# A change to a kernel

A Trainium2 kernel in raw Bass. Each change is traced through the code before it is run; then its result is given, and at the end why.

## The inputs

From the reference program:

~~~python
kernel_name = 'mk_seq_postln_d2_jaxref_r8_9af5e7'
~~~

The reference program's inputs, by name, type and shape:

~~~text
L0_attn_x: float32 [8, 256, 128]
L0_attn_Wq: float32 [128, 128]
L0_attn_Wk: float32 [128, 128]
L0_attn_Wv: float32 [128, 128]
L0_attn_Wo: float32 [128, 128]
L0_ffn_base_W: float32 [128, 128]
L0_ffn_base_b: float32 [128]
L0_ffn_shared_A: float32 [16, 128]
L0_ffn_shared_B: float32 [128, 16]
L0_ffn_routed_A: float32 [6, 16, 128]
L0_ffn_routed_B: float32 [6, 128, 16]
L0_ffn_router_W: float32 [6, 128]
L0_ffn_router_b: float32 [6]
L1_attn_w_qkv: float32 [384, 128]
L1_attn_w_conv1: float32 [128]
L1_ffn_w_gate: float32 [352, 128]
L1_ffn_w_up: float32 [352, 128]
L1_ffn_w_down: float32 [128, 352]
~~~

## The kernel

This version passes the check below. Parts that the changes do not touch are left out, as marked.

~~~python
from contextlib import ExitStack
import concourse.bass as bass
from concourse import mybir
F32 = mybir.dt.float32
I32 = mybir.dt.int32
ALU = mybir.AluOpType
ACT = mybir.ActivationFunctionType
AX_X = mybir.AxisListType.X
P = 128
MM = 512
FP4_BLOCK = 16
FP4_TOP = 6.0
MAGIC = float(2 ** 22)
MAGIC_FLOOR = 1.25 * MAGIC
TIE_DOWN = 1.0 - 2.0 ** -22
LN_EPS = 1e-5
def seq_layers(nc: bass.Bass, x_in, Wq, Wk, Wv, Wo, base_W, base_b, shared_A, shared_B, routed_A, routed_B,
               router_W, router_b, w_qkv, w_conv1, w_gate, w_up, w_down, out):
    B, S, D = x_in.shape
    TB = S // P
    NT = B * TB
    HEADS = 16
    HD = D // HEADS
    E, R, _ = routed_A.shape
    ER = E * R
    INNER = w_gate.shape[0]
    NB_X = D // FP4_BLOCK
    NB_H = INNER // FP4_BLOCK
    CH = [P, P, INNER - 2 * P]
    HALF_B, HALF_T = B // 2, NT // 2
    HALVES = 2
# ... lines 32 to 37 stand in the diff
            return ctx.enter_context(nc.sbuf_tensor(name, shape, dt))
        def sem(name):
            return ctx.enter_context(nc.semaphore(name))
        psum = ctx.enter_context(nc.psum_tensor("psum", [P, 8, MM], F32))
        bank = [psum[:, i, :] for i in range(8)]
        ident = sb("ident", [P, P])
        cent = sb("cent", [P, P])
# ... lines 45 to 52 left out
        wgu = sb("wgu", [P, 6, D]); wdn = sb("wdn", [P, INNER])
        wqT = sb("wqT", [P, D]); wkT = sb("wkT", [P, D]); woC = sb("woC", [P, D])
        weff = sb("weff", [P, D]); wsbC = sb("wsbC", [R, D])
# ... lines 56 to 62 stand in the diff
        attn = sb("attn", [P, B, D]); av_T = sb("av_T", [P, B, D]); mix = sb("mix", [P, B, D])
        junk = sb("junk", [P, 2 * QT, D])
        ss = sb("ss", [P, 4, NT]); var = sb("var", [P, 4, NT])
        rs = sb("rs", [P, 4, NT]); minus_half = sb("minus_half", [P, NT])
        lg = sb("lg", [P, NT, E]); lmax = sb("lmax", [P, NT]); le = sb("le", [P, NT, E]); ld_ = sb("ldiff", [P, NT, E])
        beat = sb("beat", [P, NT, E, E - 1]); rank = sb("rank", [P, NT, E]); top = sb("top", [P, NT, E])
        lsum = sb("lsum", [P, NT]); tsum = sb("tsum", [P, NT]); den = sb("den", [P, NT]); rden = sb("rden", [P, NT])
        gatew = sb("gatew", [P, NT, E]); hw = sb("hw", [P, NT, ER]); hwT = sb("hwT", [ER + 1, NT, P])
        agent = sb("agent", [P, NT]); agx = sb("agx", [P, HALVES, HALF_B]); krow = sb("krow", [HALF_B, HALVES, D]); kmax = sb("kmax", [HALF_B, HALVES])
        ksum = sb("ksum", [HALF_B, HALVES]); krec = sb("krec", [HALF_B, HALVES]); kprob = sb("kprob", [HALF_B, HALVES, D]); kT = sb("kT", [P, HALVES, HALF_B])
# ... lines 73 to 110 stand in the diff
        def _(sp):
            for k in range(HALVES):
                b0 = k * HALF_B
                sp.dma_start(x0[:, k * HALF_T:(k + 1) * HALF_T, :].rearrange("p (b j) d -> p b j d", j=TB),
                             tok(x_in)[:, b0:b0 + HALF_B]).then_inc(s[f"ld_x{k}"], 16)
                if k == 0:
                    for i, w in enumerate((w_gate, w_up)):
                        sp.dma_start(wgu[:, 3 * i:3 * i + 2, :],
                                     w[0:2 * P, :].rearrange("(c p) d -> p c d", p=P)).then_inc(s["ld_gate"], 16)
                        sp.dma_start(wgu[0:CH[2], 3 * i + 2, :], w[2 * P:INNER, :]).then_inc(s["ld_gate"], 16)
            sp.dma_start(wbase[:, :], base_W).then_inc(s["ld_ffn"], 16)
            sp.dma_start(wsa[:, :], shared_A).then_inc(s["ld_ffn"], 16)
            sp.dma_start(wsb[:, :], shared_B).then_inc(s["ld_ffn"], 16)
            sp.dma_start(wra[0:ER, :], routed_A.rearrange("e r i -> (e r) i")).then_inc(s["ld_ffn"], 16)
            sp.dma_start(wra[ER:ER + E, :], router_W).then_inc(s["ld_ffn"], 16)
            sp.dma_start(wrb[:, 0:ER].rearrange("o (e r) -> o e r", e=E), routed_B.rearrange("e o r -> o e r")).then_inc(s["ld_ffn"], 16)
            sp.dma_start(wrb[:, ER:ER + 1], base_b.rearrange("(o a) -> o a", a=1)).then_inc(s["ld_ffn"], 16)
# ... lines 128 to 138 stand in the diff
            pool.wait_ge(s["ident_z"], 1)
            pool.affine_select(out=ident[:, :], in_=ident[:, :], compare_op=ALU.not_equal, fill=1.0, base=0,
                               pattern=[[-1, P]], channel_multiplier=1).then_inc(s["ident"], 1)
            pool.wait_ge(s["ident"], 1)
            pool.tensor_scalar(cent[:, :], ident[:, :], 1.0, -1.0 / D, ALU.mult, ALU.add).then_inc(s["cent"], 1)
            pool.wait_ge(s["cent"], 1)
            pool.memset(wgu[CH[2]:P, 2:6:3, :], 0.0).then_inc(s["pads"], 1)
# ... lines 146 to 153 left out
            pool.dma_start(rbias[:, :], router_b.rearrange("(a e) -> a e", a=1).to_broadcast([P, E])).then_inc(s["ld_rb"], 16)
            pool.memset(minus_half[:, :], -0.5).then_inc(s["half"], 1)
# ... lines 156 to 158 left out
            def blocks(ap):
                return ap.rearrange("p (b k) -> p b k", k=FP4_BLOCK)
            def fp4_value(q, scale, dst, done):
                pool.tensor_tensor(blocks(dst), blocks(q), scale.unsqueeze(2).to_broadcast([P, scale.shape[1], FP4_BLOCK]),
                                   ALU.mult).then_inc(s[done], 1)
# ... lines 164 to 167 left out
            def inverse_root(layer, t0, n, squares, count):
                v = var[:, layer, t0:t0 + n]
                variances[0] += 1
                pool.wait_ge(s[squares], count)
                pool.tensor_scalar(v, ss[:, layer, t0:t0 + n], 1.0 / D, LN_EPS, ALU.mult, ALU.add).then_inc(s["var"], 1)
                pool.wait_ge(s["var"], variances[0])
                pool.tensor_tensor(rs[:, layer, t0:t0 + n], v, minus_half[:, 0:n], ALU.pow).then_inc(s["rs"], 1)
            inverse_root(0, 0, HALF_T, "ss1", 2)
            inverse_root(0, HALF_T, HALF_T, "ss1", 4)
            inverse_root(1, 0, HALF_T, "ss2", 2)
            inverse_root(1, HALF_T, HALF_T, "ss2", 4)
# ... lines 179 to 214 stand in the diff
                return b[:, n * w:(n + 1) * w]
            def transposes(b, src, q):
                for i in range(QT):
                    m = pe.transpose(cols(b, i), src[:, q * QT + i, :], ident[:, :])
                return m
            def attn_weights():
                pe.wait_ge(s["ident"], 1)
# ... lines 222 to 224 left out
                pe.wait_ge(s["cent"], 1)
                pe.matmul(cols(bank[7], 2), wo[:, :], cent[:, :], start=True, stop=True).then_inc(s["w1_ps"], 1)
            def keep_warm(where, spare):
                for _ in range(WARM_PRODUCTS[where]):
                    pe.matmul(spare[:, 0:P], ident[:, :], ident[:, :], start=True, stop=True)
# ... lines 230 to 236 left out
            def x0_transposes(q):
                if q == 0:
                    pe.wait_ge(s["ident"], 1)
                if q >= 2:
                    pe.wait_ge(s["x0T_sb"], q - 1)
                transposes(bank[2 + q % 2], x0, q).then_inc(s["x0T_ps"], 1)
# ... lines 243 to 284 left out
            def x1_transposes(k):
                for q in (2 * k, 2 * k + 1):
# ... lines 287 to 291 left out
                    transposes(bank[q % 2], x1, q).then_inc(s["x1T_ps"], 1)
# ... lines 293 to 323 left out
            def agent_weights():
# ... lines 325 to 328 left out
                pe.matmul(bank[5][:, 2 * D:3 * D], wqkv[:, 2, :], cent[:, :], start=True, stop=True).then_inc(s["w3_ps"], 1)
            def gate_up_weights():
                pe.wait_ge(s["wgu_q"], 1)
                pe.wait_ge(s["hwT_sb"], 4)
                for c in range(6):
                    n = CH[c % 3]
                    m = pe.transpose(bank[c // 3][:, (c % 3) * P:(c % 3) * P + n], w_q[0:n, c * D:(c + 1) * D], ident[0:n, 0:n])
# ... lines 336 to 343 stand in the diff
                return range(k * HALF_T, (k + 1) * HALF_T)
            def agent_sums(k):
                pe.wait_ge(s["agent"], k + 1)
                pe.wait_ge(s["x2"], k + 1)
                pe.wait_ge(s["x2_act"], k + 1)
# ... lines 349 to 355 left out
            def key_column(k):
                pe.wait_ge(s["kprob"], k + 1)
                pe.transpose(chain_bank[k][:, 0:HALF_B], kprob[:, k, :], ident[0:HALF_B, 0:HALF_B]).then_inc(s["kT_ps"], 1)
# ... lines 359 to 368 left out
            def score_columns(k):
# ... lines 370 to 372 left out
                m.then_inc(s["sT_ps"], 1)
            def token_sums(k):
                pe.wait_ge(s["sT"], k + 1)
                for t in of(k):
                    b = t // TB % HALF_B
                    m = pe.matmul(chain_bank[k][:, b:b + 1], x2[:, t, :], sT[:, k, t % TB, b:b + 1], start=(t % TB == 0), stop=(t % TB == TB - 1))
                m.then_inc(s["ux_ps"], 1)
            def values(k):
                pe.wait_ge(s["ux"], k + 1)
# ... lines 382 to 431 stand in the diff
            grams(0)
            x0_transposes(0)
            x0_transposes(1)
# ... lines 435 to 471 left out
            keep_warm("score rows A", bank[6])
            score_columns(0)
            token_sums(0)
            key_column(1)
# ... lines 476 to 506 stand in the diff
                act.dma_start(d[:, :], w).then_inc(s["ld_attn"], 16)
            def copy(o, i, done):
                act.activation(o, i, ACT.Copy).then_inc(s[done], 1)
            def flat(t, lo, n):
                return t[:, lo:lo + n, :].rearrange("p t d -> p (t d)")
# ... lines 512 to 520 left out
            def heads_exp(k):
                act.wait_ge(s["zd"], k + 1)
                b0 = k * HALF_B
                act.activation(zc[:, b0:b0 + HALF_B, :], zc[:, b0:b0 + HALF_B, :], ACT.Exp,
                               scale=float(HD) ** -0.5).then_inc(s["ze"], 1)
# ... lines 526 to 528 left out
            def squares(layer, q, y_of, ready, done, free=None):
                act.wait_ge(s[ready], q + 1)
                if free:
                    act.wait_ge(s[free[0]], free[1])
                for i in range(QT):
                    t = q * QT + i
                    m = act.activation(junk[:, q % 2 * QT + i, :], y_of(t), ACT.Square, accum_out=ss[:, layer, t:t + 1])
                m.then_inc(s[done], 1)
            def first_squares(q):
                squares(0, q, lambda t: y_tile(0, t), "y1_ps", "ss1", (None, None, ("ss1", 1), ("ss1", 2))[q])
# ... lines 539 to 545 stand in the diff
                    act.wait_ge(s["agent"], k + 1)
                for t in range((2 * k + 1) * QT, (2 * k + 2) * QT):
                    m = act.activation((x1, x2)[layer][:, t, :], y_tile(layer, t), ACT.Copy, scale=rs[:, layer, t:t + 1])
                m.then_inc(s[("x1_act", "x2_act")[layer]], 1)
# ... lines 550 to 554 left out
            def router_exp(k):
                act.wait_ge(s["lg"], k + 1)
                t0 = k * HALF_T
                act.activation(le[:, t0:t0 + HALF_T, :], ld_[:, t0:t0 + HALF_T, :], ACT.Exp).then_inc(s["lge"], 1)
# ... lines 559 to 574 left out
                act.activation(srow[:, k, :], chain_bank[k][0:HALF_B, 0:TB * P], ACT.Exp, bias=smax[:, k:k + 1],
                               accum_out=ssum[:, k:k + 1]).then_inc(s["srow_e"], 1)
            def sT_copy(k):
# ... lines 578 to 613 stand in the diff
                elif u == 0:
                    act.wait_ge(s["ss3"], NQ)
                for j in range(TB):
# ... lines 617 to 622 stand in the diff
            x0T_copy(0)
            x0T_copy(1)
# ... lines 625 to 635 left out
            act.activation(w_R[:, 0:6 * D], w_n[:, 0:6 * D], ACT.Abs, scale=MAGIC).then_inc(s["wgu_R"], 1)
# ... lines 637 to 661 left out
            act.activation(w_R[:, 6 * D:], w_n[:, 6 * D:], ACT.Abs, scale=MAGIC).then_inc(s["wd_R"], 1)
# ... lines 663 to 681 left out
            key_exp(1)
            sT_copy(0)
# ... lines 684 to 725 stand in the diff
            def link(ins):
                steps[0] += 1
                ins.then_inc(s["dve_step"], 1)
                dve.wait_ge(s["dve_step"], steps[0])
            def mark(ins):
                steps[0] += 1
                ins.then_inc(s["dve_step"], 1)
                return steps[0]
            def after(step):
                dve.wait_ge(s["dve_step"], step)
            def blocks(ap):
                return ap.rearrange("p (b k) -> p b k", k=FP4_BLOCK)
            def each(ap):
                return ap.unsqueeze(2).to_broadcast([ap.shape[0], ap.shape[1], FP4_BLOCK])
            def fp4_scale(src, amax, scale, inv):
                link(dve.tensor_reduce(amax, blocks(src), AX_X, ALU.max, apply_absolute_value=True))
                link(dve.tensor_scalar(scale, amax, 1.0 / FP4_TOP, 1e-12, ALU.mult, ALU.max))
                link(dve.reciprocal(inv, scale))
            def fp4_norm(src, inv, dst, done):
                dve.scalar_tensor_tensor(out=blocks(dst), in0=blocks(src), scalar=TIE_DOWN, in1=each(inv),
                                         op0=ALU.mult, op1=ALU.mult).then_inc(s[done], 1)
            def fp4_sum(a, n, t):
                link(dve.scalar_tensor_tensor(out=t, in0=a, scalar=MAGIC_FLOOR, in1=n, op0=ALU.max, op1=ALU.add))
            def fp4_code(a, t, q, done):
                dve.scalar_tensor_tensor(out=q, in0=a, scalar=MAGIC_FLOOR, in1=t, op0=ALU.max, op1=ALU.subtract).then_inc(s[done], 1)
            def fp4_value(q, scale, dst, done):
                dve.tensor_tensor(blocks(dst), blocks(q), each(scale), ALU.mult).then_inc(s[done], 1)
            def over_features(ap):
                return ap.unsqueeze(2).to_broadcast([P, ap.shape[1], D])
            def tiles(b):
                return b[:, :].rearrange("p (t d) -> p t d", d=D)
            def normalise(layer, q, src, dst, done):
                dve.tensor_tensor(dst[:, q * QT:(q + 1) * QT, :], src, over_features(rs[:, layer, q * QT:(q + 1) * QT]),
                                  ALU.mult).then_inc(s[done], 1)
# ... lines 760 to 819 left out
                normalise(layer, q, tiles(y_bank[layer][q]), (x1, x2)[layer], ("x1", "x2")[layer])
            def router(k):
                t0 = k * HALF_T
# ... lines 823 to 849 left out
                for q in (2 * k, 2 * k + 1):
                    g = slice(q * QT, (q + 1) * QT)
                    dve.tensor_tensor(hw[:, g, :].rearrange("p t (e r) -> p t e r", r=R),
                                      hr(q, 0, ER).rearrange("p t (e r) -> p t e r", r=R),
                                      gatew[:, g, :].unsqueeze(3).to_broadcast([P, QT, E, R]), ALU.mult).then_inc(s["hw"], 1)
            def agent_dots(k):
                if k == 0:
                    dve.wait_ge(s["w3_sb"], 1)
                for q in (2 * k, 2 * k + 1):
                    dve.wait_ge(s["ss2"], q + 1)
# ... lines 860 to 862 left out
            def token_scores(k):
                dve.wait_ge(s["x2_act"], k + 1)
# ... lines 865 to 869 left out
            def key_max(k):
                dve.wait_ge(s["krow_ps"], k + 1)
                link(dve.tensor_reduce(kmax[:, k:k + 1], chain_bank[k][0:HALF_B, 0:D], AX_X, ALU.max))
                dve.tensor_scalar(kmax[:, k:k + 1], kmax[:, k:k + 1], -float(D) ** -0.5, None, ALU.mult).then_inc(s["krow_m"], 1)
            def key_prob(k):
                dve.wait_ge(s["krow_e"], k + 1)
                link(dve.reciprocal(krec[:, k:k + 1], ksum[:, k:k + 1]))
                dve.tensor_scalar(kprob[:, k, :], krow[:, k, :], krec[:, k:k + 1], None, ALU.mult).then_inc(s["kprob"], 1)
            def score_max(k):
                dve.wait_ge(s["srow_ps"], k + 1)
                dve.tensor_reduce(smax[:, k:k + 1], chain_bank[k][0:HALF_B, 0:TB * P], AX_X, ALU.max, negate=True).then_inc(s["srow_m"], 1)
            def score_prob(k):
                dve.wait_ge(s["srow_e"], k + 1)
                link(dve.reciprocal(srec[:, k:k + 1], ssum[:, k:k + 1]))
                dve.tensor_scalar(sprob[:, k, :, :].rearrange("b j p -> b (j p)"), srow[:, k, :], srec[:, k:k + 1], None, ALU.mult).then_inc(s["sprob"], 1)
            def agent_out(k):
# ... lines 886 to 955 stand in the diff
            heads(1)
            gate_up_sum()
# ... lines 958 to 978 left out
            key_max(1)
            score_prob(0)
# ... lines 981 to 1026 stand in the diff
def kernel(**inputs):
    import numpy as _np
    import concourse.bacc as _bacc
# ... lines 1030 to 1042 left out
~~~

## The check

Each version is built for the chip and then run in the instruction-level simulator with its race detector on. The run must end, and the outputs must be finite and agree with the reference within bounds. A version can fail by a data race, a semaphore race, a deadlock, NaN or inf, wrong values, a read of memory that it has not written, or a refusal by the build. The simulator fills memory that was never written with NaN and refuses most reads of bytes that still belong to an earlier tile.

## Change 1, to the kernel above

~~~diff
--- before.py
+++ after.py
@@ -32,6 +32,10 @@
     QT = MM // D
     NQ = NT // QT
     UNITS = B
+    LEAD = 3
+    SLOTS = UNITS + LEAD
+    W = INNER + D
+    NB_W = W // FP4_BLOCK
     assert D == P and TB == 2 and NT == 16 and E * R == 96 and QT == 4
     with ExitStack() as ctx:
         def sb(name, shape, dt=F32):
@@ -56,7 +60,7 @@
         wraT = sb("wraT", [P, ER + E]); wrbC = sb("wrbC", [ER + 1, D])
         wagent = sb("wagent", [P, D]); wk2T = sb("wk2T", [P, D]); wv2C = sb("wv2C", [P, D])
         wguT = sb("wguT", [P, 2, INNER]); wdC = sb("wdC", [P, 3, D])
-        x0 = sb("x0", [P, NT, D]); x1 = sb("x1", [P, NT, D]); x2 = sb("x2", [P, NT, D]); x3 = sb("x3", [P, NT, D])
+        x0 = sb("x0", [P, NT, D]); x1 = sb("x1", [P, NT, D]); x2 = sb("x2", [P, NT, D])
         x0T = sb("x0T", [P, NT, P]); x1T = sb("x1T", [P, NT, P])
         gram = sb("gram", [P, B, D]); gq = sb("gq", [P, B, D]); zm = sb("zm", [P, B, D])
         zc = sb("zc", [P, B, HD]); zmax = sb("zmax", [P, B]); zsum = sb("zsum", [P, B]); zrec = sb("zrec", [P, B])
@@ -73,38 +77,46 @@
         sc = sb("sc", [P, HALVES, HALF_T]); srow = sb("srow", [HALF_B, HALVES, TB * P]); smax = sb("smax", [HALF_B, HALVES])
         ssum = sb("ssum", [HALF_B, HALVES]); srec = sb("srec", [HALF_B, HALVES]); sprob = sb("sprob", [HALF_B, HALVES, TB, P]); sT = sb("sT", [P, HALVES, TB, HALF_B])
         ux = sb("ux", [P, HALVES, HALF_B]); araw = sb("araw", [P, NT]); warm = sb("warm", [P, 1])
-        prod = sb("prod", [P, NT, D])
-        y3 = x1
+        prod = x1
         nbw, nbd = 6 * NB_X, NB_H
         w_am = sb("w_am", [P, nbw + nbd]); w_s = sb("w_s", [P, nbw + nbd]); w_r = sb("w_r", [P, nbw + nbd])
         w_n = sb("w_n", [P, 6 * D + INNER]); w_R = sb("w_R", [P, 6 * D + INNER]); w_t = sb("w_t", [P, 6 * D + INNER])
         w_q = w_t
-        GX = QT * D
-        x_am = sb("x_am", [P, NT * NB_X]); x_s = sb("x_s", [P, NT * NB_X]); x_r = sb("x_r", [P, NT * NB_X])
-        x_n = x0T[:, :, :].rearrange("p t d -> p (t d)")
-        x_R = prod[:, :, :].rearrange("p t d -> p (t d)"); x_t = sb("x_t", [P, GX]); x_q = sb("x_q", [P, NT * D])
-        xqT = sb("xqT", [P, NT, P])
-        HN = TB * INNER
-        NBU = TB * NB_H
-        sil = sb("sil", [P, 2, HN]); h = sb("h", [P, 2, HN])
-        h_am = sb("h_am", [P, 2, NBU]); h_s = sb("h_s", [P, 2, NBU]); h_r = sb("h_r", [P, 2, NBU])
-        h_n = sb("h_n", [P, 2, HN]); h_R = sb("h_R", [P, 2, HN]); h_t = sb("h_t", [P, HN]); h_q = sb("h_q", [P, 2, HN])
-        hqT = sb("hqT", [P, 2, TB, 3, P])
+        hx = sb("hx", [P, SLOTS, TB, W])
+        def am(i):
+            o = INNER + i % 4 * 32
+            return psum[:, 2:4, o:o + NB_W]
+        R_ = psum[:, 4:6, 0:W]
+        s_tie = sb("s_tie", [P, TB, NB_W]); s_val = sb("s_val", [P, 4, TB, NB_W]); s_inv = sb("s_inv", [P, 4, TB, NB_W])
+        q_n = sb("q_n", [P, 2, TB, W]); q_t = sb("q_t", [P, TB, W]); q_c = sb("q_c", [P, 2, TB, W]); q_v = sb("q_v", [P, 2, TB, W])
+        qT = x0T[:, :, :].rearrange("p (i j c) t -> p i j c t", i=2, j=TB)
+        sil = sb("sil", [P, 2, TB, INNER])
         y4, x4 = x1T, x0
         y_bank = ((bank[2], bank[3], bank[6], bank[7]), (bank[4], bank[5], bank[2], bank[3]))
         chain_bank = (bank[4], bank[7])
-        RS_AT = {(0, 0): 1, (0, 1): 2, (1, 0): 3, (1, 1): 4, (2, 0): 5, (2, 1): 6, (2, 2): 7, (2, 3): 7,
-                 (3, 0): 8, (3, 1): 9, (3, 2): 10, (3, 3): 11}
+        RS_AT = {(0, 0): 1, (0, 1): 2, (1, 0): 3, (1, 1): 4, (2, 0): 5, (2, 1): 6, (2, 2): 7, (2, 3): 8}
         names = ("rs var half ld_x0 ld_x1 ld_attn ld_gate ld_down ld_ffn ld_rb ld_agent ident_z ident cent mask pads ones "
                  "dve_step "
                  "w1_ps w1_sb w2_ps w2a_sb w2b_ps w2_sb w3_ps w3_sb wgu_n wgu_R wgu_c wgu_q wgu_ps wgu_sb wd_n wd_R wd_c wd_q wd_ps wd_sb "
                  "gram_ps gram_sb x0T_ps x0T_sb gq_ps gq_sb z_ps z_read zd ze attn avT_ps avT_sb mix_ps mix "
                  "y1_ps ss1 x1 x1_act x1T_ps x1T_sb hr_ps lg lge hw hwT_ps hwT_sb y2_ps ss2 x2 x2_act warm "
                  "agent agx_ps agx krow_ps krow_m krow_e kprob kT_ps kT vq_ps sc srow_ps srow_m srow_e sprob "
-                 "sT_ps sT ux_ps ux vb_ps y3 ss3 x3 x3_act "
-                 "x_n x_R x_c x_q x_q_first xqT_ps xqT_sb gu_ps sil h h_n h_R h_c h_q h_q_last hqT_ps hqT_sb y4_ps y4 ss4 x4 x4_last stored").split()
+                 "sT_ps sT ux_ps ux vb_ps y3 ss3 "
+                 "inv nrm mag code val qT_ps qT_sb gu_ps sil h y4_ps y4 ss4 rs4 var4 x4 stored").split()
         s = {n: sem("s_" + n) for n in names}
         block = ctx.enter_context(nc.Block())
+        def part(i):
+            return (0 if i >= LEAD else INNER), (W if i < UNITS else INNER)
+        def parts(t, i):
+            lo, hi = part(i)
+            return t[:, :, lo:hi]
+        def part_blocks(t, i):
+            lo, hi = part(i)
+            return t[:, :, lo // FP4_BLOCK:hi // FP4_BLOCK]
+        def in_blocks(ap):
+            return ap.rearrange("p j (b k) -> p j b k", k=FP4_BLOCK)
+        def y3_of(t):
+            return hx[:, t // TB, t % TB, INNER:W]
         def tok(ap):
             return ap.rearrange("b (p j) d -> p b j d", j=TB)
         @block.sync
@@ -128,11 +140,15 @@
             sp.dma_start(wqkv[:, :, :], w_qkv.rearrange("(c p) d -> p c d", p=P)).then_inc(s["ld_agent"], 16)
             sp.dma_start(wconv[:, :], w_conv1.rearrange("(p a) -> p a", a=1)).then_inc(s["ld_agent"], 16)
             sp.dma_start(wdn[:, :], w_down).then_inc(s["ld_down"], 16)
-            for g in range(NQ):
-                sp.wait_ge(s["x4" if g < NQ - 1 else "x4_last"], g + 1 if g < NQ - 1 else 1)
+            for g in range(NQ - 1):
+                sp.wait_ge(s["x4"], 2 * g + 2)
                 sp.dma_start(tok(out)[:, 2 * g:2 * g + 2],
                              x4[:, g * QT:(g + 1) * QT, :].rearrange("p (b j) d -> p b j d", j=TB)).then_inc(s["stored"], 16)
-            sp.wait_ge(s["stored"], 16 * NQ)
+            for u in (UNITS - 2, UNITS - 1):
+                sp.wait_ge(s["x4"], u + 1)
+                sp.dma_start(tok(out)[:, u:u + 1],
+                             x4[:, u * TB:(u + 1) * TB, :].rearrange("p (b j) d -> p b j d", j=TB)).then_inc(s["stored"], 16)
+            sp.wait_ge(s["stored"], 16 * (NQ + 1))
         @block.gpsimd
         def _(pool):
             pool.memset(ident[:, :], 0.0).then_inc(s["ident_z"], 1)
@@ -179,36 +195,45 @@
             pool.wait_ge(s["wd_c"], 1)
             pool.wait_ge(s["wgu_q"], 1)
             fp4_value(w_n[:, 6 * D:], w_s[:, nbw:], w_q[:, 6 * D:], "wd_q")
-            before = [("wd_q", 1)]
-            def input_value(g):
-                n = QT * NB_X
-                pool.wait_ge(s["x_c"], g + 1)
-                pool.wait_ge(s[before[0][0]], before[0][1])
-                fp4_value(x_n[:, g * GX:(g + 1) * GX], x_s[:, g * n:(g + 1) * n], x_q[:, g * GX:(g + 1) * GX], "x_q")
-                before[0] = ("x_q", g)
-            def hidden_value(u):
-                i = u % 2
-                pool.wait_ge(s["h_c"], u + 1)
-                pool.wait_ge(s[before[0][0]], before[0][1])
-                if u >= 2:
-                    pool.wait_ge(s["hqT_ps"], TB * (u - 1))
-                fp4_value(h_n[:, i, :], h_s[:, i, :], h_q[:, i, :], "h_q")
-                before[0] = ("h_q", u + 1)
+            def slot_norm(i):
+                pool.wait_ge(s["inv"], i + 1)
+                pool.tensor_tensor(in_blocks(parts(q_n[:, i % 2], i)), in_blocks(parts(hx[:, i], i)),
+                                   part_blocks(s_inv[:, i % 4], i).unsqueeze(3).to_broadcast([P, TB, (part(i)[1] - part(i)[0]) // FP4_BLOCK, FP4_BLOCK]),
+                                   ALU.mult).then_inc(s["nrm"], 1)
+            def slot_value(i):
+                pool.wait_ge(s["code"], i + 1)
+                if i >= 2:
+                    pool.wait_ge(s["qT_ps"], TB * (i - 1))
+                pool.tensor_tensor(in_blocks(parts(q_v[:, i % 2], i)), in_blocks(parts(q_c[:, i % 2], i)),
+                                   part_blocks(s_val[:, i % 4], i).unsqueeze(3).to_broadcast([P, TB, (part(i)[1] - part(i)[0]) // FP4_BLOCK, FP4_BLOCK]),
+                                   ALU.mult).then_inc(s["val"], 1)
+            def inverse_root_out(u0, n):
+                t0, w = u0 * TB, n * TB
+                v = var[:, 3, t0:t0 + w]
+                pool.wait_ge(s["ss4"], u0 + n)
+                pool.tensor_scalar(v, ss[:, 3, t0:t0 + w], 1.0 / D, LN_EPS, ALU.mult, ALU.add).then_inc(s["var4"], n)
+                pool.wait_ge(s["var4"], u0 + n)
+                pool.tensor_tensor(rs[:, 3, t0:t0 + w], v, minus_half[:, 0:w], ALU.pow).then_inc(s["rs4"], n)
+            slot_norm(0)
+            slot_norm(1)
+            slot_value(0)
             inverse_root(2, 0, QT, "ss3", 1)
+            slot_value(1)
+            slot_norm(2)
             inverse_root(2, QT, QT, "ss3", 2)
-            input_value(1)
-            inverse_root(2, 2 * QT, 2 * QT, "ss3", 4)
-            for k in range(UNITS):
-                if k in (2, 4):
-                    input_value(k // 2 + 1)
-                if k:
-                    hidden_value(k - 1)
-                if k in (5, 7):
-                    inverse_root(3, (k - 5) // 2 * QT, QT, "ss4", k - 3)
-            inverse_root(3, 2 * QT, QT, "ss4", 6)
-            inverse_root(3, 3 * QT, QT, "ss4", 8)
+            for i in range(3, SLOTS + 2):
+                if i < SLOTS:
+                    slot_norm(i)
+                if i <= SLOTS:
+                    slot_value(i - 1)
+                if i in (4, 5):
+                    inverse_root(2, (i - 2) * QT, QT, "ss3", i - 1)
+                if i in (8, 10, 12):
+                    inverse_root_out(i - 8, 2)
+            inverse_root_out(UNITS - 2, 1)
+            inverse_root_out(UNITS - 1, 1)
         WARM_PRODUCTS = {"agent sums A": 4, "key softmax A": 8, "score rows A": 2,
-                         "score softmax B": 12, "token sums B": 2, "last units": 4, "last products": 2, "start": 6}
+                         "start": 6}
         @block.tensor
         def _(pe):
             def cols(b, n, w=D):
@@ -336,8 +361,9 @@
                 m.then_inc(s["wgu_ps"], 1)
             def down_weights():
                 pe.wait_ge(s["wd_q"], 1)
+                pe.wait_ge(s["wgu_sb"], 1)
                 for c in range(3):
-                    m = pe.matmul(bank[5][0:CH[c], c * D:(c + 1) * D], w_q[:, 6 * D + c * P:6 * D + c * P + CH[c]], cent[:, :],
+                    m = pe.matmul(bank[0][0:CH[c], c * D:(c + 1) * D], w_q[:, 6 * D + c * P:6 * D + c * P + CH[c]], cent[:, :],
                                   start=True, stop=True)
                 m.then_inc(s["wd_ps"], 1)
             def of(k):
@@ -382,50 +408,51 @@
                 for b in range(HALF_B):
                     m = pe.matmul(cols(chain_bank[k], b), ux[:, k, b:b + 1].to_broadcast([P, P]), wv2C[:, :], start=True, stop=True)
                 m.then_inc(s["vb_ps"], 1)
-            def input_transposes(g):
-                if g:
-                    pe.wait_ge(s["x_q"], g)
-                else:
-                    pe.wait_ge(s["x_q_first"], 1)
-                if g == 0:
-                    pe.wait_ge(s["y3"], 2)
-                else:
-                    pe.wait_ge(s["xqT_sb"], g)
-                for i in range(QT):
-                    t = g * QT + i
-                    m = pe.transpose(cols(bank[4], i), x_q[:, t * D:(t + 1) * D], ident[:, :])
-                m.then_inc(s["xqT_ps"], 1)
+            CHUNK_AT = (0, P, 3 * P)
+            def slot_transposes(i):
+                pe.wait_ge(s["val"], i + 1)
+                if 1 <= i <= LEAD:
+                    pe.wait_ge(s["qT_sb"], TB * i)
+                if i == LEAD:
+                    pe.wait_ge(s["y3"], NQ)
+                for j in range(TB):
+                    if i > LEAD:
+                        pe.wait_ge(s["qT_sb"], TB * (i - 1) + j + 1)
+                    if i < LEAD:
+                        m = pe.transpose(bank[6][:, j * P:(j + 1) * P], q_v[:, i % 2, j, INNER:W], ident[:, :])
+                    else:
+                        for c in range(3):
+                            m = pe.transpose(bank[6 + j][0:CH[c], CHUNK_AT[c]:CHUNK_AT[c] + P],
+                                             q_v[:, i % 2, j, c * P:c * P + CH[c]], ident[:, :])
+                        if i < UNITS:
+                            m = pe.transpose(bank[6 + j][:, 2 * P:3 * P], q_v[:, i % 2, j, INNER:W], ident[:, :])
+                        m.then_inc(s["qT_ps"], 1)
+                if i < LEAD:
+                    m.then_inc(s["qT_ps"], TB)
             def gate_up(u):
                 if u == 0:
                     pe.wait_ge(s["wgu_sb"], 2)
-                pe.wait_ge(s["xqT_sb"], u * TB // QT + 1)
+                    pe.wait_ge(s["wd_sb"], 1)
                 for j in range(TB):
+                    pe.wait_ge(s["qT_sb"], TB * u + j + 1)
                     if u:
-                        pe.wait_ge(s["h"], TB * (u - 1) + j + 1)
-                    for i in range(2):
-                        m = pe.matmul(bank[2 * j + i][:, 0:INNER], xqT[:, u * TB + j, :], wguT[:, i, :], start=True, stop=True)
-                    m.then_inc(s["gu_ps"], 1)
-            def hidden_transposes(u):
-                if u < UNITS - 1:
-                    pe.wait_ge(s["h_q"], u + 1)
-                else:
-                    pe.wait_ge(s["h_q_last"], 1)
-                if u:
-                    pe.wait_ge(s["hqT_sb"], TB * u)
+                        pe.wait_ge(s["sil"], TB * (u - 1) + j + 1)
+                    if u > LEAD:
+                        pe.wait_ge(s["y4"], u - LEAD)
+                    pe.matmul(bank[j][:, 0:INNER], qT[:, u % 2, j, 2, :], wguT[:, 0, :], start=True, stop=True)
+                    if j == 0:
+                        pe.wait_ge(s["inv"], u + LEAD)
+                    pe.matmul(bank[2 + j][:, 0:INNER], qT[:, u % 2, j, 2, :], wguT[:, 1, :], start=True, stop=True).then_inc(s["gu_ps"], 1)
+            def down(u):
+                i = u + LEAD
+                if i >= UNITS and u:
+                    pe.wait_ge(s["y4"], u)
                 for j in range(TB):
+                    pe.wait_ge(s["qT_sb"], TB * i + j + 1)
+                    pe.wait_ge(s["sil"], min(TB * i + j + 1, TB * UNITS))
                     for c in range(3):
-                        o = j * INNER + c * P
-                        m = pe.transpose(bank[6 - j][0:CH[c], c * P:(c + 1) * P], h_q[:, u % 2, o:o + CH[c]], ident[:, :])
-                    m.then_inc(s["hqT_ps"], 1)
-            def down(u):
-                if u:
-                    pe.wait_ge(s["y4"], u)
-                else:
-                    pe.wait_ge(s["y3"], 4)
-                for j in range(TB):
-                    pe.wait_ge(s["hqT_sb"], TB * u + j + 1)
-                    for c in range(3):
-                        m = pe.matmul(cols(bank[7], j), hqT[0:CH[c], u % 2, j, c, :], wdC[0:CH[c], c, :], start=(c == 0), stop=(c == 2))
+                        o = (0, 1, 3)[c]
+                        m = pe.matmul(bank[j][:, INNER:W], qT[0:CH[c], i % 2, j, o, :], wdC[0:CH[c], c, :], start=(c == 0), stop=(c == 2))
                 m.then_inc(s["y4_ps"], 1)
             pe.wait_ge(s["ident"], 1)
             keep_warm("start", bank[1])
@@ -476,31 +503,21 @@
             values(0)
             value_query(1)
             down_weights()
+            slot_transposes(0)
             score_rows(1)
-            keep_warm("score softmax B", bank[6])
+            gate_up(0)
             score_columns(1)
-            keep_warm("token sums B", bank[6])
             token_sums(1)
-            input_transposes(0)
+            slot_transposes(1)
             values(1)
-            gate_up(0)
-            pe.wait_ge(s["wd_sb"], 1)
-            for k in range(UNITS + 2):
-                if k == UNITS:
-                    pe.wait_ge(s["h"], TB * UNITS)
-                    keep_warm("last units", bank[0])
-                if k >= 2:
-                    hidden_transposes(k - 2)
-                if k >= UNITS:
-                    keep_warm("last products", bank[0])
-                if k + 1 < UNITS:
-                    gate_up(k + 1)
-                if k == 0:
-                    input_transposes(1)
-                if k >= 2:
-                    down(k - 2)
-                if k in (2, 4):
-                    input_transposes(k // 2 + 1)
+            gate_up(1)
+            slot_transposes(2)
+            gate_up(2)
+            for i in range(LEAD, SLOTS):
+                slot_transposes(i)
+                if i < UNITS:
+                    gate_up(i)
+                down(i - LEAD)
         @block.scalar
         def _(act):
             for w, d in ((Wq, wq), (Wk, wk), (Wv, wv), (Wo, wo)):
@@ -539,7 +556,7 @@
             def second_squares(q):
                 squares(1, q, lambda t: y_tile(1, t), "y2_ps", "ss2", (("ss1", 3), ("ss1", 4), ("ss2", 1), ("ss2", 2))[q])
             def third_squares(q):
-                squares(2, q, lambda t: y3[:, t, :], "y3", "ss3", (("ss2", 3), ("ss2", 4), ("ss3", 1), ("ss3", 2))[q])
+                squares(2, q, y3_of, "y3", "ss3", (("ss2", 3), ("ss2", 4), ("ss3", 1), ("ss3", 2))[q])
             def odd_rows(layer, k):
                 act.wait_ge(s["rs"], RS_AT[layer, k])
                 if layer == 1:
@@ -578,36 +595,31 @@
                 small(k, "sT_ps", sT[:, k, :, :].rearrange("p j b -> p (j b)"), chain_bank[k][:, 0:TB * HALF_B], "sT")
             def ux_copy(k):
                 small(k, "ux_ps", ux[:, k, :], chain_bank[k][:, 0:HALF_B], "ux")
-            def normalise(layer, q):
-                y, x, done = {2: (y3, x3, "x3_act"), 3: (y4, x4, "x4")}[layer]
-                act.wait_ge(s["rs"], RS_AT[layer, q])
-                for i in range(QT):
-                    t = q * QT + i
-                    m = act.activation(x[:, t, :], y[:, t, :], ACT.Copy, scale=rs[:, layer, t:t + 1])
-                m.then_inc(s[done], 1)
-            def input_abs(g):
-                act.wait_ge(s["x_n"], g + 1)
-                act.activation(x_R[:, g * GX:(g + 1) * GX], x_n[:, g * GX:(g + 1) * GX], ACT.Abs, scale=MAGIC).then_inc(s["x_R"], 1)
-            def input_T(g):
-                act.wait_ge(s["xqT_ps"], g + 1)
-                copy(flat(xqT, g * QT, QT), bank[4], "xqT_sb")
-            def silu(u):
-                if u >= 2:
-                    act.wait_ge(s["h"], TB * (u - 1))
+            def slot_magnitude(i):
+                act.wait_ge(s["nrm"], i + 1)
+                if i:
+                    act.wait_ge(s["code"], i)
+                act.activation(parts(R_, i), parts(q_n[:, i % 2], i), ACT.Abs, scale=MAGIC).then_inc(s["mag"], 1)
+            def slot_T(i):
+                if i < LEAD:
+                    act.wait_ge(s["qT_ps"], TB * (i + 1))
+                    act.activation(qT[:, i % 2, :, 2, :], bank[6][:, 0:TB * P].rearrange("p (j t) -> p j t", j=TB),
+                                   ACT.Copy).then_inc(s["qT_sb"], TB)
+                    return
+                n = 3 if i < UNITS else 2
                 for j in range(TB):
-                    act.wait_ge(s["gu_ps"], TB * u + j + 1)
-                    act.activation(sil[:, u % 2, j * INNER:(j + 1) * INNER], bank[2 * j][:, 0:INNER], ACT.Silu).then_inc(s["sil"], 1)
-            def h_abs(u):
-                act.wait_ge(s["h_n"], u + 1)
-                act.activation(h_R[:, u % 2, :], h_n[:, u % 2, :], ACT.Abs, scale=MAGIC).then_inc(s["h_R"], 1)
-            def h_T(u):
-                if u >= 2:
-                    act.wait_ge(s["y4_ps"], u - 1)
-                for j in range(TB):
-                    act.wait_ge(s["hqT_ps"], TB * u + j + 1)
-                    act.activation(hqT[:, u % 2, j, 0:2, :].rearrange("p c d -> p (c d)"), bank[6 - j][:, 0:2 * P], ACT.Copy)
-                    copy(hqT[0:CH[2], u % 2, j, 2, :], bank[6 - j][0:CH[2], 2 * P:3 * P], "hqT_sb")
-            def y4_squares(u):
+                    act.wait_ge(s["qT_ps"], TB * i + j + 1)
+                    act.activation(qT[:, i % 2, j, 0:n, :].rearrange("p c t -> p (c t)"), bank[6 + j][:, 0:n * P], ACT.Copy)
+                    copy(qT[0:CH[2], i % 2, j, 3, :], bank[6 + j][0:CH[2], 3 * P:4 * P], "qT_sb")
+            def silu(u, j):
+                t = u * TB + j
+                if j == 0:
+                    act.wait_ge(s["rs"], RS_AT[2, t // QT])
+                    if u >= 2:
+                        act.wait_ge(s["h"], u - 1)
+                act.wait_ge(s["gu_ps"], t + 1)
+                act.activation(sil[:, u % 2, j, :], bank[j][:, 0:INNER], ACT.Silu, scale=rs[:, 2, t:t + 1]).then_inc(s["sil"], 1)
+            def out_squares(u):
                 act.wait_ge(s["y4"], u + 1)
                 if u >= QT:
                     act.wait_ge(s["ss4"], u - QT + 1)
@@ -617,6 +629,12 @@
                     t = u * TB + j
                     m = act.activation(junk[:, t % (2 * QT), :], y4[:, t, :], ACT.Square, accum_out=ss[:, 3, t:t + 1])
                 m.then_inc(s["ss4"], 1)
+            def out_rows(u):
+                act.wait_ge(s["rs4"], u + 1)
+                for j in range(TB):
+                    t = u * TB + j
+                    m = act.activation(x4[:, t, :], y4[:, t, :], ACT.Copy, scale=rs[:, 3, t:t + 1])
+                m.then_inc(s["x4"], 1)
             act.wait_ge(s["ident"], 1)
             act.activation(warm[:, :], ident[:, 0:1], ACT.Exp).then_inc(s["warm"], 1)
             gram_copy(0)
@@ -684,42 +702,44 @@
             ux_copy(0)
             kT_copy(1)
             third_squares(0)
+            slot_magnitude(0)
             third_squares(1)
             act.wait_ge(s["wd_ps"], 1)
-            act.activation(wdC[:, 0:2, :].rearrange("p c d -> p (c d)"), bank[5][:, 0:2 * D], ACT.Copy)
-            copy(wdC[0:CH[2], 2, :], bank[5][0:CH[2], 2 * D:3 * D], "wd_sb")
+            act.activation(wdC[:, 0:2, :].rearrange("p c d -> p (c d)"), bank[0][:, 0:2 * D], ACT.Copy)
+            copy(wdC[0:CH[2], 2, :], bank[0][0:CH[2], 2 * D:3 * D], "wd_sb")
+            slot_magnitude(1)
+            slot_T(0)
             score_exp(1)
             act.wait_ge(s["warm"], 1)
             act.activation(warm[:, :], ident[:, 0:1], ACT.Silu)
-            input_abs(0)
             sT_copy(1)
+            slot_T(1)
+            silu(0, 0)
+            silu(0, 1)
             ux_copy(1)
-            input_T(0)
-            silu(0)
+            slot_magnitude(2)
+            silu(1, 0)
+            silu(1, 1)
             third_squares(2)
-            input_abs(1)
             third_squares(3)
-            for k in range(UNITS + 3):
-                if 2 <= k < UNITS + 2:
-                    h_T(k - 2)
-                if k + 1 < UNITS:
-                    silu(k + 1)
-                if k == 7:
-                    normalise(3, 0)
-                if k < UNITS:
-                    h_abs(k)
-                if k in (0, 2, 4):
-                    input_T(k // 2 + 1)
-                if k == 1:
-                    normalise(2, 3)
-                if 3 <= k:
-                    y4_squares(k - 3)
-                if k in (1, 3):
-                    input_abs(k // 2 + 2)
-                if k == 8:
-                    normalise(3, 1)
-                if k == 9:
-                    normalise(3, 2)
+            slot_magnitude(3)
+            slot_T(2)
+            silu(2, 0)
+            silu(2, 1)
+            slot_magnitude(4)
+            for m in range(5, SLOTS + 6):
+                if m - 2 < SLOTS:
+                    slot_T(m - 2)
+                if 0 <= m - 6 < UNITS:
+                    out_squares(m - 6)
+                if m - 2 < UNITS:
+                    silu(m - 2, 0)
+                if 0 <= m - 9 < UNITS:
+                    out_rows(m - 9)
+                if m - 2 < UNITS:
+                    silu(m - 2, 1)
+                if m < SLOTS:
+                    slot_magnitude(m)
         @block.vector
         def _(dve):
             steps = [0]
@@ -886,70 +906,47 @@
                 dve.wait_ge(s["vb_ps"], k + 1)
                 for q in (2 * k, 2 * k + 1):
                     b0 = 2 * (q % 2)
-                    dve.tensor_tensor(y3[:, q * QT:(q + 1) * QT, :].rearrange("p (b j) d -> p b j d", j=TB),
+                    dve.tensor_tensor(hx[:, 2 * q:2 * q + 2, :, INNER:W],
                                       tiles(chain_bank[k])[:, b0:b0 + 2, :].unsqueeze(2).to_broadcast([P, 2, TB, D]),
                                       x2[:, q * QT:(q + 1) * QT, :].rearrange("p (b j) d -> p b j d", j=TB),
                                       ALU.add).then_inc(s["y3"], 1)
-            def xf(t, g):
-                return t[:, g * GX:(g + 1) * GX]
-            def input_first(g):
-                src = x3[:, g * QT:(g + 1) * QT, :].rearrange("p t d -> p (t d)")
-                n = QT * NB_X
-                dve.wait_ge(s["x3"] if g < 3 else s["x3_act"], g + 1 if g < 3 else 1)
-                fp4_scale(src, x_am[:, g * n:(g + 1) * n], x_s[:, g * n:(g + 1) * n], x_r[:, g * n:(g + 1) * n])
-                fp4_norm(src, x_r[:, g * n:(g + 1) * n], xf(x_n, g), "x_n")
-            def input_second(g):
-                n = QT * NB_X
-                dve.wait_ge(s["x_R"], g + 1)
-                if g:
-                    dve.wait_ge(s["x_c"], g)
-                fp4_sum(xf(x_R, g), xf(x_n, g), x_t[:, :])
-                fp4_code(xf(x_R, g), x_t[:, :], xf(x_n, g), "x_c")
-            def hidden_mult(u):
-                i = u % 2
+            def slot_first(i):
+                if i == LEAD:
+                    dve.wait_ge(s["h"], 1)
+                elif i > LEAD and i - LEAD < UNITS:
+                    dve.wait_ge(s["h"], i - LEAD + 1)
+                if i < UNITS:
+                    dve.wait_ge(s["y3"], i // 2 + 1)
+                a = part_blocks(am(i), i)
+                link(dve.tensor_reduce(a, in_blocks(parts(hx[:, i], i)), AX_X, ALU.max, apply_absolute_value=True))
+                tied = mark(dve.tensor_scalar(part_blocks(s_tie, i), a, 1.0 / (FP4_TOP * TIE_DOWN), 1e-12 / TIE_DOWN, ALU.mult, ALU.max))
+                dve.tensor_scalar(part_blocks(s_val[:, i % 4], i), a, 1.0 / FP4_TOP, 1e-12, ALU.mult, ALU.max)
+                after(tied)
+                dve.reciprocal(part_blocks(s_inv[:, i % 4], i), part_blocks(s_tie, i)).then_inc(s["inv"], 1)
+            def slot_sum(i):
+                dve.wait_ge(s["mag"], i + 1)
+                return mark(dve.scalar_tensor_tensor(out=parts(q_t, i), in0=parts(R_, i), scalar=MAGIC_FLOOR, in1=parts(q_n[:, i % 2], i),
+                                                     op0=ALU.max, op1=ALU.add))
+            def slot_code(i, sums):
+                if i >= 2:
+                    dve.wait_ge(s["val"], i - 1)
+                after(sums)
+                dve.scalar_tensor_tensor(out=parts(q_c[:, i % 2], i), in0=parts(R_, i), scalar=MAGIC_FLOOR, in1=parts(q_t, i),
+                                         op0=ALU.max, op1=ALU.subtract).then_inc(s["code"], 1)
+            def hidden(u):
                 for j in range(TB):
-                    tile = slice(j * INNER, (j + 1) * INNER)
-                    dve.wait_ge(s["sil"], TB * u + j + 1)
-                    dve.tensor_tensor(h[:, i, tile], sil[:, i, tile], bank[2 * j + 1][:, 0:INNER], ALU.mult).then_inc(s["h"], 1)
-            def hidden_max(u):
-                i = u % 2
-                dve.wait_ge(s["h"], TB * (u + 1))
-                return mark(dve.tensor_reduce(h_am[:, i, :], blocks(h[:, i, :]), AX_X, ALU.max, apply_absolute_value=True))
-            def hidden_scale(u, maxima):
-                i = u % 2
-                if u >= 2:
-                    dve.wait_ge(s["h_q"], u - 1)
-                after(maxima)
-                return mark(dve.tensor_scalar(h_s[:, i, :], h_am[:, i, :], 1.0 / FP4_TOP, 1e-12, ALU.mult, ALU.max))
-            def hidden_inverse(u, scales):
-                i = u % 2
-                after(scales)
-                return mark(dve.reciprocal(h_r[:, i, :], h_s[:, i, :]))
-            def hidden_norm(u, inverses):
-                i = u % 2
-                after(inverses)
-                fp4_norm(h[:, i, :], h_r[:, i, :], h_n[:, i, :], "h_n")
-            def hidden_sum(u):
-                i = u % 2
-                dve.wait_ge(s["h_R"], u + 1)
-                if u:
-                    dve.wait_ge(s["h_c"], u)
-                return mark(dve.scalar_tensor_tensor(out=h_t[:, :], in0=h_R[:, i, :], scalar=MAGIC_FLOOR, in1=h_n[:, i, :], op0=ALU.max, op1=ALU.add))
-            def hidden_code(u, sums):
-                i = u % 2
-                after(sums)
-                fp4_code(h_R[:, i, :], h_t[:, :], h_n[:, i, :], "h_c")
+                    t = u * TB + j
+                    dve.wait_ge(s["sil"], t + 1)
+                    m = dve.scalar_tensor_tensor(out=hx[:, u + LEAD, j, 0:INNER], in0=sil[:, u % 2, j, :], scalar=rs[:, 2, t:t + 1],
+                                                 in1=bank[2 + j][:, 0:INNER], op0=ALU.mult, op1=ALU.mult)
+                m.then_inc(s["h"], 1)
             def result(u):
                 dve.wait_ge(s["y4_ps"], u + 1)
-                dve.tensor_tensor(y4[:, u * TB:(u + 1) * TB, :], tiles(bank[7])[:, 0:TB, :], x3[:, u * TB:(u + 1) * TB, :],
-                                  ALU.add).then_inc(s["y4"], 1)
-            def input_value_first():
-                input_second(0)
-                dve.wait_ge(s["x_c"], 1)
-                fp4_value(xf(x_n, 0), x_s[:, 0:QT * NB_X], xf(x_q, 0), "x_q_first")
-            def norm_input(q):
-                dve.wait_ge(s["rs"], RS_AT[2, q])
-                normalise(2, q, y3[:, q * QT:(q + 1) * QT, :], x3, "x3")
+                for j in range(TB):
+                    t = u * TB + j
+                    m = dve.scalar_tensor_tensor(out=y4[:, t, :], in0=y3_of(t), scalar=rs[:, 2, t:t + 1],
+                                                 in1=bank[j][:, INNER:W], op0=ALU.mult, op1=ALU.add)
+                m.then_inc(s["y4"], 1)
             gate_up_first()
             heads(0)
             heads_end(0)
@@ -981,46 +978,26 @@
             key_prob(1)
             down_second()
             agent_out(0)
+            dve.wait_ge(s["x2_act"], 2)
+            slot_first(0)
+            slot_first(1)
+            slot_code(0, slot_sum(0))
             token_scores(1)
-            norm_input(0)
+            slot_code(1, slot_sum(1))
             score_max(1)
-            input_first(0)
+            slot_first(2)
             score_prob(1)
-            input_value_first()
-            norm_input(1)
-            input_first(1)
-            agent_out(1)
-            for k in range(UNITS + 3):
-                if k < UNITS:
-                    hidden_mult(k)
-                if k < UNITS:
-                    maxima = hidden_max(k)
-                if k in (2, 4):
-                    input_first(k // 2 + 1)
-                if 1 <= k <= UNITS:
-                    sums = hidden_sum(k - 1)
-                if k < UNITS:
-                    scales = hidden_scale(k, maxima)
-                if k >= 3:
-                    result(k - 3)
-                if k in (0, 2, 4):
-                    input_second(k // 2 + 1)
-                if k < UNITS:
-                    inverses = hidden_inverse(k, scales)
-                if 1 <= k <= UNITS:
-                    hidden_code(k - 1, sums)
-                if k < UNITS:
-                    hidden_norm(k, inverses)
-                if k == UNITS:
-                    i = (UNITS - 1) % 2
-                    dve.wait_ge(s["h_c"], UNITS)
-                    dve.wait_ge(s["hqT_ps"], TB * (UNITS - 2))
-                    fp4_value(h_n[:, i, :], h_s[:, i, :], h_q[:, i, :], "h_q_last")
-                if k == 1:
-                    dve.wait_ge(s["rs"], RS_AT[2, 2])
-                    normalise(2, 2, y3[:, 2 * QT:3 * QT, :], x3, "x3")
-            dve.wait_ge(s["rs"], RS_AT[3, 3])
-            normalise(3, 3, y4[:, 3 * QT:, :], x4, "x4_last")
+            for m in range(LEAD, SLOTS + LEAD):
+                if m - LEAD < UNITS:
+                    hidden(m - LEAD)
+                if m < SLOTS:
+                    slot_first(m)
+                if m == LEAD:
+                    agent_out(1)
+                if 0 <= m - 2 * LEAD < UNITS:
+                    result(m - 2 * LEAD)
+                if m - 1 < SLOTS:
+                    slot_code(m - 1, slot_sum(m - 1))
 _INS = ['L0_attn_x', 'L0_attn_Wq', 'L0_attn_Wk', 'L0_attn_Wv', 'L0_attn_Wo', 'L0_ffn_base_W', 'L0_ffn_base_b',
         'L0_ffn_shared_A', 'L0_ffn_shared_B', 'L0_ffn_routed_A', 'L0_ffn_routed_B', 'L0_ffn_router_W',
         'L0_ffn_router_b', 'L1_attn_w_qkv', 'L1_attn_w_conv1', 'L1_ffn_w_gate', 'L1_ffn_w_up', 'L1_ffn_w_down']
~~~

### Trace

1. The hunks in order.
 - Constants: `LEAD = 3`, `SLOTS = 11`, `W = INNER + D`, `NB_W`.
 - Buffers: `x3`, the separate `prod`, and the `x_*`, `h_*`, `xqT`, `hqT` buffers go. `prod = x1`. New are `hx`, `s_tie`, `s_val`, `s_inv`, `q_n`, `q_t`, `q_c`, `q_v`. `qT` is a view of `x0T`. `am(i)` sits in banks 2-3 and `R_` in banks 4-5. Semaphores are renamed.
 - Sync: three stores of two batches, then two of one.
 - Pool: `slot_norm`, `slot_value`, `inverse_root_out`.
 - PE: down weights move from bank 5 to bank 0. Slot transposes use banks 6-7, gate banks 0-1, up banks 2-3, down the tails of banks 0-1.
 - ACT: `slot_magnitude`, `slot_T`, `silu`, `out_squares`, `out_rows`.
 - DVE: `slot_first`, `slot_sum`, `slot_code`, `hidden`, `result`.

2. Shapes. `memset(wgu[CH[2]:P...])` needs `INNER < 384`, so W < 512 and `NB_W` < 32. The last `am` column is at most INNER + 96 + NB_W, under 512. Each bank's view fits in it. Transpose chunks start at 0, 128, 256 (the y3 part) and 384, which fills 512 columns. `part` gives slots 0-2 only `[INNER, W)`, slots 3-7 `[0, W)`, slots 8-10 `[0, INNER)`. `hx` has 11 slots, each written once: y3 of unit i and h of unit i-3.

3. Space. With INNER taken as 352 for scale, removed bytes per partition are near 74.5 KB and added bytes near 77 KB. Growth is about 2.4 KB and some allocations are left out, so no total is formed.

4. Operand legality. Pool touches only `q_*`, `hx`, `s_*`, all SBUF. `slot_sum` takes `R_` from PSUM and `q_n` from SBUF; `hidden` and `result` each take one PSUM tensor. This meets the Trainium skill's PSUM page, which allows a VectorE instruction one PSUM tensor input. All PSUM writes are fp32. The new patterns have at most three free dims, as `router` has.

5. Do banks 2-3 collide between DVE (`am`, `hidden`) and PE (up product)? `gate_up(u)` waits `inv` >= u+3 before bank 2, so `slot_first(u+2)` is done. Its `s_val` op reads `am` ahead of the reciprocal that carries `inv`, and the skill calls the VectorE queue strict FIFO. The next DVE access is `hidden(u)`, behind `sil`, behind `gu_ps`. For u=0 the wait is 3 (`slot_first(2)`), for u=3 it is 6, for u=7 it is 10. Before the first `am` write, `dve.wait_ge(s["x2_act"], 2)` ends ACT's read of bank 3. That closes the pair.

6. Banks 0-1: ACT reads `[0:INNER]`, DVE reads `[INNER:W]`, PE writes both. `down(u)` waits `sil` >= 2(u+3)+j+1, capped at 16, so silu has left bank j. `gate_up(i)` with i>3 waits `y4` >= i-3, so `result(i-4)` has left; `silu(i)` follows `gu_ps`. For the tail `down(5)` waits `y4` >= 5. `gate_up(3)` needs no `y4` wait because no down product precedes it. Each accumulation group is complete before the next `start=True` in its bank.

7. Banks 4-5: `slot_magnitude(0)` follows `nrm` 1, `inv` 1 and `agent_out(0)`, the last reader of bank 4. Later, magnitude(i) waits `code` >= i, so `slot_code(i-1)` has read `R_`. The down weights, formerly in bank 5, now use bank 0 behind `wgu_sb` >= 1. The lines that increment `wgu_sb` are left out. `gate_up(0)` waits `wd_sb` before reusing bank 0.

8. Banks 6-7: `slot_transposes(1)` to `(3)` wait `qT_sb` 2, 4, 6. At i=3 `y3` >= 4 covers `agent_out(1)` reading bank 7. For i=4, j=0/1 it waits 7/8, exactly the slot 3 copies. Increments: slots 0-2 give one +2 each; from slot 3 each j gives +1. So `qT_ps` is 6 after slot 2 and 22 at the end. The copies match. The skill's key-constraints list says compute semaphores go by 1; these +2 increments, and those of `var4` and `rs4`, are the one form not seen elsewhere. Each semaphore has one incrementing engine, and every wait value counts the steps of 2 correctly.

9. Ring reuse. `q_n[i%2]`: `slot_norm(i)` waits `inv` i+1, and `slot_first(i)` comes after `slot_code(i-2)` on DVE. `q_c`: `slot_code(i)` waits `val` >= i-1. `q_v`: `slot_value(i)` waits `qT_ps` 2(i-1). `s_val[i%4]` and `s_inv[i%4]`: `slot_first(i+4)` follows `slot_code(i+2)`, which needs `val` i+1 and `mag` i+3. `sil`: `silu(u)` waits `h` >= u-1. `qT[i%2]`: transposes(i) come after `gate_up(i-2)` and `down(i-5)` on PE, and the skill says matmuls complete in program order. All close.

10. Start-up deadlock? `slot_first(0)` feeds norm(0), magnitude(0), code(0), value(0), then transposes(0). `score_rows(1)` needs `token_scores(1)`, which stands after `slot_code(0)`. `gate_up(0)` needs `inv` 3; `slot_first(2)` stands after `score_max(1)`, which needs only `score_rows(1)`, already issued ahead of `gate_up(0)`. `score_prob(1)` needs `score_exp(1)`, behind `slot_T(0)`. `slot_T(1)` needs `val` 2 and `sT_copy(1)`. `silu(0)` needs `rs` 5 from `ss3` 1. `ux_copy(1)` then releases `values(1)`, and `agent_out(1)` follows `slot_first(3)`. No loop forms.

11. Middle trip. ACT m=6: `slot_T(4)` needs transposes(4), `val` 5; `out_squares(0)` needs `result(0)` at DVE m=6, after `hidden(3)` (`sil` 8, issued at ACT m=5). `silu(4)` needs `gu_ps` 9, `y4` 1 and `inv` 7, all earlier. Magnitude(6) needs `code` 6; `slot_code(5)` needs `mag` 6, issued at ACT m=5. `RS_AT` 7 and 8 match Pool at i=4 and 5 with `ss3` 3 and 4.

12. Tail. ACT m=9 `out_rows(0)` needs `rs4` 1: Pool i=8 waits `ss4` 2, from ACT m=7, and `code` 8, from `mag` 8 at ACT m=7. Pool i=10 waits `ss4` 4 (ACT m=9) before `out_rows(2)` at m=11. Pool i=12 waits `ss4` 6 (m=11) before `out_rows(4)` at m=13. Units 6 and 7 come at m=15 and 16, the last trip of `range(5, 17)`. DVE ends at m=13 with `result(7)`. Stores: 5 × 16 = 80 = `16 * (NQ + 1)`.

13. Values. Block scaling commutes with the positive factor `rs`, so raw y3 may be quantised; silu gets `scale=rs`, `hidden` multiplies the up product by `rs`, and `result` adds `y3*rs`. `s_inv` folds in `TIE_DOWN` once. DVE reads of `rs` follow `sil`, which ACT raised after its `rs` wait. For `prod = x1`, `agent_dots` waits `ss2` q+1, after the y2 products; its tile index is left out.

14. The riskiest new access is `am` in the up-product banks; `pe.wait_ge(s["inv"], u + LEAD)` and the `h` waits in `slot_first` close it. What stays open is `prod` over `x1`, the bank 0 reader, and the +2 increments, none shown to fail. The forecast is a pass.

Verdict before the run: it passes the check (chance of passing: 77 in 100).

### Result

The version passed the check. It also gave the right result on a Trainium2 chip.

## Why change 1 passed

A near version failed with a data race:

~~~text
RaceCondition: Single-core race (core 0)
WRITE(psum) without proper synchronization with prior op READ(psum) which is DVE instruction #122, but this WRITE is only synchronized with DVE instructions through #121.
Prior Instruction I-1396 : DVE TensorScalarPtr out=[dt.float32@s_val_set+22:[[240, 128], [30, 2], [1, 8]]] in=[dt.float32@psum_set+1398:[[4096, 128], [512, 2], [1, 8]], 0.16666666666666666, 0.000000000001] op0=AluOpType.mult reverse0=False op1=AluOpType.max reverse1=False apply_transpose=False is_tensor_scalar_addr=False is_scalar_tensor_tensor=False is_tensor_tensor_scan=False negate_second_output=False 
[cut]
~~~

From that version to this one:

~~~diff
--- before.py
+++ after.py
@@ -84,5 +84,7 @@
         w_q = w_t
         hx = sb("hx", [P, SLOTS, TB, W])
-        am = psum[:, 2:4, INNER:INNER + NB_W]
+        def am(i):
+            o = INNER + i % 4 * 32
+            return psum[:, 2:4, o:o + NB_W]
         R_ = psum[:, 4:6, 0:W]
         s_tie = sb("s_tie", [P, TB, NB_W]); s_val = sb("s_val", [P, 4, TB, NB_W]); s_inv = sb("s_inv", [P, 4, TB, NB_W])
@@ -916,5 +918,5 @@
                 if i < UNITS:
                     dve.wait_ge(s["y3"], i // 2 + 1)
-                a = part_blocks(am, i)
+                a = part_blocks(am(i), i)
                 link(dve.tensor_reduce(a, in_blocks(parts(hx[:, i], i)), AX_X, ALU.max, apply_absolute_value=True))
                 tied = mark(dve.tensor_scalar(part_blocks(s_tie, i), a, 1.0 / (FP4_TOP * TIE_DOWN), 1e-12 / TIE_DOWN, ALU.mult, ALU.max))
~~~

The easiest break was in `am`, the scratch that every `slot_first` writes, then reads twice. Only the `s_tie` op is marked and awaited through `after(tied)`. The `s_val` op goes unawaited, and no wait on `inv` stands before the next slot's `tensor_reduce`.

The near version kept one address, `am = psum[:, 2:4, INNER:INNER + NB_W]`. Its message names the read: output at `s_val_set+22`, eight blocks, input at `psum_set+1398`. That is 1024 + 352 + 22, slot 0's `s_val` op, DVE #122. The offending write is synchronized only through #121, likely the marked `s_tie` op. The write is unnamed; it is likely the `tensor_reduce` of `slot_first(1)`.

Now `o = INNER + i % 4 * 32` separates neighbouring slots: 30 columns in a stride of 32, ending at 352 + 96 + 30 = 478, inside the 512-column bank and clear of the up product's 352 columns. Slot 4 returns to slot 0's address only after DVE has waited on `mag`, which descends from `nrm` and so from `inv`, raised by the reciprocal behind that read.

The deciding rule comes from the message: program order on DVE does not order a write after an earlier read. Whether the near version would harm a chip is not run.

The trace in hindsight. The forecast was right, but the race the near version shows was never tested: step 5 closes `am` against PE and ACT, and step 9 omits its reuse between slots.
Step 4 is false: "Pool touches only `q_*`, `hx`, `s_*`". `inverse_root_out` also uses `ss`, `var`, `rs` and `minus_half`, all SBUF.
Step 14 is false: "the `h` waits in `slot_first` close it". Those waits begin only at slot 3, so none stands between `slot_first(0)` and `slot_first(1)`; there only the rotated address from `i % 4 * 32` protects `am`. The `inv` wait does close the PE side.
The space figures recount to 74528 removed and 76912 added bytes, growth 2384. Steps 7 and 13 rest partly on left-out lines. The pass settles the doubts on space, `prod = x1`, the bank 0 readers and the +2 increments.

To carry over. When scratch is reused by successive steps on one DVE queue, list every reader of the old contents and find a wait covering the last one before the next write. If only an earlier reader is awaited, check that the addresses rotate and that a wait covers the read before an address returns.
